# A change to a kernel

A Trainium2 kernel in Tile for eight cores. Each change is traced through the code before it is run; then its result is given, and at the end why.

## The inputs

From the reference program:

~~~python
kernel_name = 'mk_decoder_postln_d1_seqx_r4_9ede7a'
~~~

The reference program's inputs, by name, type and shape, before any split over the cores:

~~~text
x: bfloat16 [4, 512, 512]
fside_BxS2xS2_0: bfloat16 [4, 512, 512]
ctx_1024: bfloat16 [4, 512, 256]
L0_attn_Wq: bfloat16 [512, 512]
L0_attn_bq: bfloat16 [512]
L0_attn_Wk: bfloat16 [512, 512]
L0_attn_bk: bfloat16 [512]
L0_attn_Wv: bfloat16 [512, 512]
L0_attn_bv: bfloat16 [512]
L0_attn_Wg: bfloat16 [512, 512]
L0_attn_bg: bfloat16 [512]
L0_attn_Wo: bfloat16 [512, 512]
L0_attn_bo: bfloat16 [512]
L0_ffn_gate_w: bfloat16 [8, 512]
L0_ffn_w1: bfloat16 [1408, 512]
L0_ffn_w3: bfloat16 [1408, 512]
L0_ffn_w2: bfloat16 [512, 1408]
L0_ffn_a1: bfloat16 [8, 16, 512]
L0_ffn_b1: bfloat16 [8, 1408, 16]
L0_ffn_a3: bfloat16 [8, 16, 512]
L0_ffn_b3: bfloat16 [8, 1408, 16]
L0_ffn_a2: bfloat16 [8, 16, 1408]
L0_ffn_b2: bfloat16 [8, 512, 16]
~~~

## The kernel

This version passes the check below. Parts that the changes do not touch are left out, as marked.

~~~python
from contextlib import ExitStack, contextmanager
import numpy as np
import ml_dtypes
import concourse.bass as bass
from concourse import mybir
from concourse.libnrt import PhysicalAddress, get_dma_mask_from_physical, logical_to_physical_core_id
BF = mybir.dt.bfloat16
F32 = mybir.dt.float32
F16 = mybir.dt.float16
I32 = mybir.dt.int32
U32 = mybir.dt.uint32
ALU = mybir.AluOpType
ACTF = mybir.ActivationFunctionType
AX = mybir.AxisListType
ALL = ("core_a", "core_b", "hbm")
GROUPS = [list(range(8))]
EPS_Q = 1e-6
QOFF = 1536.0
def input_shard_spec():
    return {
        "x": (("core_a", "core_b"), "hbm", None),
        "fside_BxS2xS2_0": (("core_a", "core_b"), None, None),
# ... lines 23 to 33 left out
def _tables():
# ... lines 35 to 47 left out
    for h in range(2):
# ... lines 49 to 51 left out
        cc, sc = np.tile(c[:, perm].T, (4, 1)), np.tile(s[:, perm].T, (4, 1))
# ... lines 53 to 56 left out
    return consts, ranks
def kernel(tc, ins, outs):
    with ExitStack() as es:
        _body(tc, ins, outs, es)
def _route(arm, src, dst):
    s = logical_to_physical_core_id(src, arm.node_id_4)
    d = logical_to_physical_core_id(dst, arm.node_id_4)
    return PhysicalAddress.from_phys(d, node_id=arm.node_id_4), get_dma_mask_from_physical(s, d)
def _body(tc, ins, outs, es):
# ... lines 66 to 68 left out
    wk = es.enter_context(tc.sbuf_pool(name="wk", bufs=2))
    sa = early.enter_context(tc.sbuf_pool(name="sa", bufs=1))
    psp = early.enter_context(tc.psum_pool(name="ps", bufs=1))
    def T(shape, dt, name):
        return sb.tile(shape, dt, name=name)
    def A(shape, dt, name, tag=None, bufs=1):
        if tag is None:
            return sa.tile(shape, dt, name=name)
        return sa.tile(shape, dt, name=name, tag=tag, bufs=bufs)
    def bank(tag="b", bufs=4):
        return psp.tile([128, 512], F32, name="pf", tag=tag, bufs=bufs)
    def bank16(dt=BF, tag="t", bufs=2):
        return psp.tile([128, 512 if dt == F32 else 1024], dt, name="ph", tag=tag, bufs=bufs)
    V, S, P, G, SY = nc.vector, nc.scalar, nc.tensor, nc.gpsimd, nc.sync
# ... lines 83 to 91 left out
    for _ in range(5):
# ... lines 93 to 96 left out
    S.dma_start(out=cst[:], in_=consts_d[:, 0:128])
    cst2 = T([128, 384], BF, "cst2")
    ident = cst[:]
# ... lines 100 to 102 left out
    W = {}
    def load_w(nm, eng):
        W[nm] = A([128, 4, 512], BF, "W%s_n" % nm, "wn", 4)
        eng.dma_start(out=W[nm][:], in_=ins["L0_attn_W" + nm].rearrange("(a p) c -> p a c", p=128))
# ... lines 107 to 122 left out
    G.dma_start(out=brow[0:1, 1, :], in_=ins["L0_attn_bv"][:].unsqueeze(0))
    G.dma_start(out=bcol[:, 1, :], in_=ins["L0_attn_bg"][:].rearrange("(a p) -> p a", p=128))
    G.dma_start(out=brow[0:1, 2, :], in_=ins["L0_attn_bo"][:].unsqueeze(0))
# ... lines 126 to 128 left out
    w3_n = A([88, 8, 128], BF, "w3_n")
    SY.dma_start(out=w1_n[:], in_=ins["L0_ffn_w1"].rearrange("(a p) k -> p a k", p=88))
    SY.dma_start(out=w3_n[:], in_=ins["L0_ffn_w3"].rearrange("(a p) k -> p a k", p=88))
    w2_n = A([64, 1408], BF, "w2_n")
    SY.dma_start(out=w2_n[:], in_=ins["L0_ffn_w2"][:, :])
    a1_n = A([16, 2, 512], BF, "a1_n")
    SY.dma_start(out=a1_n[:, 0, :], in_=ins["L0_ffn_a1"][0])
    SY.dma_start(out=a1_n[:, 1, :], in_=ins["L0_ffn_a3"][0])
    a2_n = A([16, 1408], BF, "a2_n")
    SY.dma_start(out=a2_n[:], in_=ins["L0_ffn_a2"][0])
    bn = T([128, 26, 16], BF, "bn")
    G.dma_start(out=bn[:, 0:11], in_=ins["L0_ffn_b1"][0].rearrange("(a p) r -> p a r", p=128))
    G.dma_start(out=bn[:, 11:22], in_=ins["L0_ffn_b3"][0].rearrange("(a p) r -> p a r", p=128))
    G.dma_start(out=bn[:, 22:26], in_=ins["L0_ffn_b2"][0].rearrange("(a p) r -> p a r", p=128))
    evn = T([128, 8, 416], BF, "evn")
    fs_n = T([128, 4, 512], BF, "fs_n")
    SY.dma_start(out=fs_n[:], in_=ins["fside_BxS2xS2_0"][0].rearrange("(a p) c -> p a c", p=128))
    cx_n = T([128, 4, 256], BF, "cx_n")
    SY.dma_start(out=cx_n[:], in_=ins["ctx_1024"][0].rearrange("(a p) c -> p a c", p=128))
    gw_n = T([8, 512], BF, "gw_n")
    G.dma_start(out=gw_n[:], in_=ins["L0_ffn_gate_w"][:, :])
    pid_v = nc.vector.partition_id()
    pair0 = (pid_v // 2) * 2
    identf = T([128, 128], F32, "identf")
    V.tensor_copy(identf[:], ident)
    identh = T([128, 128], F16, "identh")
    V.tensor_copy(identh[:], ident)
    sel4 = T([4, 4, 128], BF, "sel4")
    V.tensor_copy(sel4[:], identf[0:4, 0:4].unsqueeze(2).to_broadcast([4, 4, 128]))
    iota8 = T([128, 8], F32, "iota8")
    G.iota(iota8[:], pattern=[[1, 8]], base=0, channel_multiplier=0, allow_small_or_imprecise_dtypes=True)
    epsc = T([128, 2], F32, "epsc")
    G.memset(epsc[:, 0:1], 1e-5)
    G.memset(epsc[:, 1:2], 1e-6)
    qoff = T([128, 2], F32, "qoff")
    G.memset(qoff[:, 0:1], QOFF)
    G.memset(qoff[:, 1:2], -QOFF)
    prev = A([128, 132], BF, "prev")
    nbg = A([128, 4], F32, "nbg")
    lnh = A([128, 1], F32, "lnh")
    G.memset(lnh[:], float(np.log(0.5)))
    bq = A([128, 4], F32, "bq")
    hmask = A([128, 1], F32, "hmask")
    @contextmanager
    def behind(*instructions):
        with ExitStack() as st:
            for i in instructions:
                st.enter_context(tc.issue_after(i.ins))
            yield
    def flat(ap):
        return ap.rearrange("p a b -> p (a b)")
    def gather(dst, srcs):
        with tc.collective(replica_groups=GROUPS, shared_outs=[dst], sems=1, stream="w") as cc:
            inc = sum(
                cc.remote_dma_broadcast_einops(o, i, remote_sem=cc.sems[0], repeat=pat) for o, i, pat in srcs
            )
            cc.wait_inc(cc.sems[0], inc, acquire=[dst])
    gather(evn[:], [(evn[:], bn[:].rearrange("p a r -> p (a r)"), "R p f -> S p R f")])
    xT = A([128, 4, 256], BF, "xT")
    ps = bank16()
    for ct in range(4):
        for tt in range(2):
            o = (ct * 2 + tt) * 128
            P.transpose(ps[:, o : o + 128], x_n[:, tt, ct * 128 : ct * 128 + 128], ident)
    V.tensor_copy(flat(xT[:]), ps[:])
    P.matmul(wps[:], onesb[:], warm[:], start=True, stop=True)
    WT = {}
    def transpose_w(nm, acts=(0, 1)):
        src = W[nm]
        WT[nm] = A([128, 4, 512], BF, "WT" + nm, "wt", 3)
        for c0 in (0, 2):
            ps = bank16()
            for c in range(2):
                for nt in range(4):
                    o = (c * 4 + nt) * 128
                    P.transpose(ps[:, o : o + 128], src[:, nt, (c0 + c) * 128 : (c0 + c + 1) * 128], ident)
            o, i = flat(WT[nm][:, c0 : c0 + 2, :]), ps[:]
            if nm == "q":
# ... lines 207 to 211 left out
    def evens_odds(ap):
        return ap.rearrange("p (m i two) -> p m two i", two=2, i=16)
    for tt in range(2):
        ps = bank()
# ... lines 216 to 221 left out
    def elu1(out, s, w):
        m = wk.tile([128, 512], BF, name="em")
        e = wk.tile([128, 512], BF, name="ee")
        r = wk.tile([128, 512], BF, name="er")
        V.tensor_scalar(m[:, 0:w], s, 0.0, None, ALU.min)
        S.activation(e[:, 0:w], m[:, 0:w], ACTF.Exp)
        V.tensor_scalar(r[:, 0:w], s, 0.0, None, ALU.max)
        V.tensor_tensor(out, r[:, 0:w], e[:, 0:w], ALU.add)
    for tt in range(2):
# ... lines 231 to 245 left out
    ps = bank("z", 1)
# ... lines 247 to 249 left out
        ps = bank()
# ... lines 251 to 257 left out
    for tt in range(2):
        ps = bank()
# ... lines 260 to 266 left out
        ps = bank()
# ... lines 268 to 283 left out
    st = A([128, 132], BF, "st")
    def spread(out, src):
        V.tensor_tensor(
            out.rearrange("p g (h e) -> p g h e", h=4),
            src.rearrange("p (g e) -> p g e", g=4).unsqueeze(2).to_broadcast([128, 4, 4, 32]),
            blk44,
            ALU.mult,
        )
    def k_of(tt, rows, g):
        return kf[0:rows, tt, g * 128 : g * 128 + 128]
# ... lines 294 to 303 left out
        ps = bank()
# ... lines 305 to 326 left out
        ps = bank()
# ... lines 328 to 336 left out
    PZ = A([128, 4, 128], BF, "PZ")
# ... lines 338 to 342 left out
    def fill(bank_, n, *instructions):
        with behind(*instructions):
            for _ in range(n):
                P.matmul(bank_, onesb[:], cst2[:, 0:256], start=True, stop=True)
    class Side:
        def __init__(self, src, nk, name):
            self.src, self.nk = src, nk
            self.wT = T([128, nk, 512], BF, name + "T")
            self.col = T([128, nk], F32, name + "c")
        def half(self, c0, **kw):
            ps = bank16(**kw)
            for c in range(2):
                for nt in range(4):
                    o = (c * 4 + nt) * 128
                    P.transpose(ps[:, o : o + 128], self.src[:, nt, (c0 + c) * 128 : (c0 + c + 1) * 128], ident)
            for c in range(2):
                V.tensor_reduce(self.col[:, c0 + c : c0 + c + 1], ps[:, c * 512 : c * 512 + 512], AX.X, ALU.max, apply_absolute_value=True)
            self.pending = (flat(self.wT[:, c0 : c0 + 2, :]), ps)
            V.tensor_scalar(self.col[:, c0 : c0 + 2], self.col[:, c0 : c0 + 2], EPS_Q, None, ALU.max)
            V.reciprocal(self.col[:, c0 : c0 + 2], self.col[:, c0 : c0 + 2])
        def keep(self):
            S.copy(self.pending[0], self.pending[1][:])
    evi = T([128, 26, 128], BF, "evi")
    for u in range(0, 26, 8):
        m = min(8, 26 - u)
        G.tensor_copy(
            evi[:, u : u + m].rearrange("p a (e r) -> p a e r", r=16),
            evn[:, :, u * 16 : (u + m) * 16].rearrange("p e (a r) -> p a e r", r=16),
        )
    side_f, side_c = Side(fs_n, 4, "f"), Side(cx_n, 2, "c")
    with behind(pz_last):
        side_f.half(0, tag="p", bufs=1)
    oT = A([128, 4, 256], BF, "oT")
    for g0 in (0, 2):
        pn, pd = bank(), bank()
        for z, pt in ((1, pd), (0, pn)):
            first = True
            for gi in range(2):
                g = g0 + gi
                for c in range(4):
                    P.matmul(
                        pt[:, gi * 256 + c * 64 : gi * 256 + c * 64 + 64],
                        Zblk[:, c, g, :] if z else Sblk[c][:, g, :],
                        qf[:, g, c * 64 : c * 64 + 64],
                        start=first,
                        stop=False,
                        skip_group_check=True,
                    )
                    first = False
            for gi in range(2):
                g = g0 + gi
                nmm = P.matmul(pt[:, gi * 256 : gi * 256 + 256], (PZ if z else Pblk)[:, g, :], qf[:, g, :], start=False, stop=gi == 1, skip_group_check=True)
        dd = wk.tile([128, 512], F32, name="dd")
        dn = wk.tile([128, 512], F32, name="dn")
        S.activation(dd[:], pd[:], ACTF.Ln, bias=epsc[:, 1:2])
        dlast = S.activation(dd[:], dd[:], ACTF.Exp, scale=-1.0, bias=lnh[:])
        V.scalar_tensor_tensor(dn[:], flat(ug[:, g0 : g0 + 2, :]), 1.0, pn[:], ALU.add, ALU.mult)
        olast = V.tensor_tensor(flat(oT[:, g0 : g0 + 2, :]), dn[:], dd[:], ALU.mult)
    with behind(dlast):
        side_f.keep()
    with behind(nmm, dlast):
        gwT = T([128, 4, 8], BF, "gwT")
        ps = bank16(tag="z", bufs=1)
        for kt in range(4):
            P.transpose(ps[:, kt * 8 : kt * 8 + 8], gw_n[:, kt * 128 : kt * 128 + 128], ident[0:8, 0:8])
        S.copy(flat(gwT[:]), ps[:, 0:32])
    with behind(nmm, olast):
        side_f.half(2, tag="t", bufs=2)
    with behind(dlast):
        side_f.keep()
    fill(bank("z", 1)[:, 0:256], 8, nmm)
    def stats(z):
        st6 = wk.tile([128, 6], F32, name="st6")
        mv = wk.tile([128, 2], F32, name="mv")
        V.bn_stats(st6[:], z)
        V.bn_aggr(mv[:], st6[:])
        return mv
    def layernorm(out, z):
        mv = stats(z)
        rs = wk.tile([128, 1], F32, name="rs")
        S.activation(rs[:], mv[:, 1:2], ACTF.Ln, bias=epsc[:, 0:1])
        last = S.activation(rs[:], rs[:], ACTF.Exp, scale=-0.5)
        V.tensor_scalar(out, z, mv[:, 0:1], rs[:], ALU.subtract, ALU.mult)
        return last
    x1b = T([128, 2, 512], BF, "x1b")
    po = [bank(), bank()]
    for tt in range(2):
        P.matmul(po[tt][:], onesb[0:1, :], brow[0:1, 2, :], start=True, stop=False)
        P.matmul(po[tt][:], ident, x_n[:, tt, :], start=False, stop=False)
    for c0 in (0, 2):
        for tt in range(2):
            for ct in (c0, c0 + 1):
                omm = P.matmul(po[tt][:], oT[:, ct, tt * 128 : tt * 128 + 128], WT["o"][:, ct, :], start=False, stop=ct == 3)
    for tt in range(2):
        last = layernorm(x1b[:, tt, :], po[tt][:])
    with behind(omm, last):
        pay = T([128, 2416], BF, "pay")
        for w, src in ((0, w1_n), (1, w3_n)):
            ps = bank16(tag="b", bufs=4)
            for a in range(8):
                P.transpose(ps[:, a * 88 : a * 88 + 88], src[:, a, :], ident[0:88, 0:88])
            S.copy(pay[:, w * 704 : w * 704 + 704], ps[:, 0:704])
        def fsplit(ap, j):
            v = ap.rearrange("p (a i) -> p a i", a=2)
            if j < 10:
                return v[:, j // 5, (j % 5) * 128 : (j % 5) * 128 + 128]
            return v[:, :, 640:704]
        w2t = A([64, 128], BF, "w2t")
        G.tensor_copy(w2t[:].rearrange("p (a i) -> p a i", a=2), fsplit(w2_n[:], 10))
        a2t = A([16, 128], BF, "a2t")
        G.tensor_copy(a2t[:].rearrange("p (a i) -> p a i", a=2), fsplit(a2_n[:], 10))
        ps = bank16(tag="p", bufs=1)
        for j in range(11):
            P.transpose(ps[:, j * 64 : j * 64 + 64], fsplit(w2_n[:], j) if j < 10 else w2t[:], ident[0:64, 0:64])
        S.copy(pay[:, 1408:2112], ps[:, 0:704])
        ps = bank16(tag="z", bufs=1)
        for w in range(2):
            for kt in range(4):
                o = (w * 4 + kt) * 16
                P.transpose(ps[:, o : o + 16], a1_n[:, w, kt * 128 : kt * 128 + 128], ident[0:16, 0:16])
        for j in range(11):
            o = 128 + j * 16
            P.transpose(ps[:, o : o + 16], fsplit(a2_n[:], j) if j < 10 else a2t[:], ident[0:16, 0:16])
        S.copy(pay[:, 2112:2416], ps[:, 0:304])
    ev = T([128, 8, 2416], BF, "ev")
    ev16 = T([128, 3328], BF, "ev16")
    early.close()
    late = es.enter_context(tc.sbuf_pool(name="sx", bufs=1, reuse_waits="tile"))
    wk2 = es.enter_context(tc.sbuf_pool(name="wk2", bufs=2, reuse_waits="tile"))
    mid = ExitStack()
    psp = mid.enter_context(tc.psum_pool(name="ps2", bufs=1, reuse_waits="tile"))
    def L(shape, dt, name):
        return late.tile(shape, dt, name=name)
    spare = bank("b", 4)[:, 0:256]
    def pair_max(col, n, name, aside=None):
        ps = bank16(F32, bufs=2)
        tp = P.transpose(ps[0:n, 0:128], col, identf[:])
        mine = L([n, 128], F32, name + "_mine")
        sent = V.tensor_copy(mine[:], ps[0:n, 0:128])
        every = T([n, 8, 128], F32, name + "_every")
        with tc.collective(replica_groups=GROUPS, shared_outs=[every[:]], sems=1, stream="s") as cc:
            inc = cc.remote_dma_broadcast_einops(every[:], mine[:], remote_sem=cc.sems[0], repeat="R p f -> S p R f")
            cc.wait_inc(cc.sems[0], inc, acquire=[every[:]])
        if aside is not None:
            with behind(tp, sent):
                aside()
        else:
            fill(bank("b", 4)[:, 0:256], 9, tp)
        two = every[:, bass.ds(pair0, 2), :]
        out = L([n, 128], F32, name + "_max")
        V.tensor_tensor(out[:], two[:, 0, :], two[:, 1, :], ALU.max)
        ps = bank16(F32, bufs=2)
        fill(bank("b", 4)[:, 0:256], 8, P.transpose(ps[:, 0:n], out[:], identf[0:n, 0:n]))
        return ps[:, 0:n], every
    def diag(cols, n, name, eng=None):
        d = L([128, n, 128], BF, name)
        for t in range(n):
            if eng is S:
                S.activation(d[:, t, :], ident, ACTF.Copy, scale=cols[:, t : t + 1])
                continue
            (eng or V).tensor_scalar(d[:, t, :], ident, cols[:, t : t + 1], None, ALU.mult)
        return d
    def smooth(amax, rw, n, name, table=None):
        q = L([128, n], F32, name + "_q")
        sb_ = L([128, 1, n], BF, name + "_sb")
        sf = L([128, 2, n], F32, name + "_sf")
        V.scalar_tensor_tensor(q[:], amax, EPS_Q, rw[:], ALU.max, ALU.mult)
        S.activation(q[:], q[:], ACTF.Ln)
        S.activation(q[:], q[:], ACTF.Exp, scale=0.5)
        if table:
            tc.keep_in_program_order(S.preload_act_table_set(table))
        V.tensor_scalar(sb_[:, 0, :], q[:], EPS_Q, None, ALU.max)
        V.tensor_copy(sf[:, 0, :], sb_[:, 0, :])
        ds = diag(sf[:, 0, :], n, name + "_ds")
        V.reciprocal(sf[:, 1, :], sf[:, 0, :])
        return ds, sf[:, 1, :]
    def quant_layer(name, xT_, wT, ds, r, nk, xqT, wqT):
        n = nk * 128
        mm = L([128, 6], F32, name + "mm")
        sc = L([128, 6], F32, name + "sc")
        iv = L([128, 6], F32, name + "iv")
        y = L([128, 6, n], F16, name + "y")
        yd = L([128, 6, n], BF, name + "yd")
        tiles = []
        nd = 6 if nk == 2 else 4
        xr = L([128, nk, 256], BF, name + "xr")
        def scaled(t):
            if t < 4:
                ps = bank("b", 4)
                for k in range(nk):
                    mm_ = P.matmul(ps[:, k * 128 : k * 128 + 128], wT[:, k, t * 128 : t * 128 + 128], ds[:, k, :], start=k == 0, stop=True, skip_group_check=True)
            else:
                ps = bank16(tag="w", bufs=2)
                for k in range(nk):
                    mm_ = P.transpose(ps[:, k * 128 : k * 128 + 128], xr[:, k, (t - 4) * 128 : (t - 4) * 128 + 128], ident)
            tiles.append(ps)
            V.tensor_reduce(mm[:, t : t + 1], ps[:, 0:n], AX.X, ALU.max, apply_absolute_value=True)
            return mm_
        def scales(a, b):
            V.tensor_scalar(sc[:, a:b], mm[:, a:b], EPS_Q, 1.0 / 127.0, ALU.max, ALU.mult)
            V.reciprocal(iv[:, a:b], sc[:, a:b])
            for t in range(a, b):
                if t < 4:
                    S.activation(y[:, t, :], tiles[t][:, 0:n], ACTF.Identity, bias=qoff[:, 0:1], scale=iv[:, t : t + 1])
                else:
                    V.tensor_scalar(y[:, t, :], tiles[t][:, 0:n], iv[:, t : t + 1], QOFF, ALU.mult, ALU.add)
                V.tensor_scalar(y[:, t, :], y[:, t, :], QOFF, -127.0, ALU.subtract, ALU.max)
                if t < nd:
                    V.tensor_scalar(yd[:, t, :], y[:, t, :], 127.0, sc[:, t : t + 1], ALU.min, ALU.mult)
        def turn(a, out, act, tag="t"):
            deq = a < nd
            ps = bank16(BF if deq else F16, tag=tag, bufs=2)
            pv_ = ps[:, 0 : nk * 256].rearrange("p (k t c) -> p k t c", k=nk, t=2)
            for t in range(2):
                for k in range(nk):
                    last = P.transpose(pv_[:, k, t, :], (yd if deq else y)[:, a + t, k * 128 : k * 128 + 128], ident if deq else identh[:])
            src = ps[:, 0 : nk * 256].rearrange("p (k c) -> p k c", k=nk)
            if not deq:
                return last, V.tensor_scalar(out, src, 127.0, None, ALU.min)
            return last, (S.copy if act else V.tensor_copy)(out, src)
        scaled(0)
        scaled(1)
        for k in range(nk):
            V.tensor_scalar(xr[:, k, :], xT_[:, k, :], r[:, k : k + 1], None, ALU.mult)
        scales(0, 2)
        scaled(2)
        scaled(3)
        scales(2, 4)
        scaled(4)
        fill(bank("t", 2)[:, 0:256], 10 if nk == 4 else 5, scaled(5))
        turn(0, wqT[:, :, 0:256], True)
        scales(4, 6)
        _, last_copy = turn(2, wqT[:, :, 256:512], True)
        last, _ = turn(4, xqT[:], False, "w")
        return sc[:, 4:6], last, last_copy
    def absmax_cols(col, pT):
        V.tensor_reduce(col, pT, AX.X, ALU.max, apply_absolute_value=True)
    axc = L([128, 2, 4], F32, "axc")
    x1T = L([128, 4, 256], BF, "x1T")
    for tt in range(2):
        ps = bank16(bufs=2)
        for ct in range(4):
            P.transpose(ps[:, ct * 128 : ct * 128 + 128], x1b[:, tt, ct * 128 : ct * 128 + 128], ident)
        pT = ps[:, 0:512].rearrange("p (a b) -> p a b", a=4)
        absmax_cols(axc[:, tt, :], pT)
        S.copy(x1T[:, :, tt * 128 : tt * 128 + 128], pT)
    axm = L([128, 4], F32, "axm")
    V.tensor_tensor(axm[:], axc[:, 0, :], axc[:, 1, :], ALU.max)
    aT_seen = L([1, 1], F32, "seen")
    def turn16(u):
        m = min(8, 26 - u * 8)
        ps = bank16(tag="w", bufs=2)
        for j in range(m):
            P.transpose(ps[:, j * 128 : j * 128 + 128], evi[:, u * 8 + j, :], ident)
        S.copy(ev16[:, u * 1024 : u * 1024 + m * 128], ps[:, 0 : m * 128])
    def beside():
        turn16(0)
    ax, ax_every = pair_max(axm[:], 4, "ax", beside)
    seen = G.tensor_copy(aT_seen[:], ax_every[0:1, 0, 0:1])
    with tc.issue_after(seen.ins):
        gather(ev[:], [(ev[q * 32 : q * 32 + 32], pay[q * 32 : q * 32 + 32, :], "R p f -> S p R f") for q in range(4)])
    ds, rs_ = smooth(ax, side_f.col, 4, "s1", "silu_and_others")
    xqT = L([128, 4, 256], BF, "xqT")
    wqT = L([128, 4, 512], BF, "wqT")
    xs, last_turn, last_copy = quant_layer("q1", x1T, side_f.wT, ds, rs_, 4, xqT, wqT)
    with behind(last_turn, last_copy):
        side_c.half(0, tag="w", bufs=2)
        side_c.keep()
    aT = L([128, 2, 256], BF, "aT")
    aac = L([128, 2, 2], F32, "aac")
    for tt in range(2):
        ps = bank("b", 4)
        for ct in range(4):
            hmm = P.matmul(ps[:], xqT[:, ct, tt * 128 : tt * 128 + 128], wqT[:, ct, :], start=ct == 0, stop=ct == 3)
        sg = wk2.tile([128, 256], F32, name="sg")
        hsilu = S.activation(sg[:], ps[:, 0:256], ACTF.Silu, scale=xs[:, tt : tt + 1])
        aN = wk2.tile([128, 256], BF, name="aN")
        V.scalar_tensor_tensor(aN[:], ps[:, 256:512], xs[:, tt : tt + 1], sg[:], ALU.mult, ALU.mult)
        ps = bank16(bufs=2)
        for it in range(2):
            tp_am = P.transpose(ps[:, it * 128 : it * 128 + 128], aN[:, it * 128 : it * 128 + 128], ident)
        pT = ps[:, 0:256].rearrange("p (a b) -> p a b", a=2)
        absmax_cols(aac[:, tt, :], pT)
        cp_am = S.copy(aT[:, :, tt * 128 : tt * 128 + 128], pT)
    tc.keep_in_program_order(S.preload_act_table_set("natural_log_exp_and_others"))
    with behind(hmm, hsilu):
        turn16(1)
    fill(bank("b", 4)[:, 0:256], 6, hmm)
    aam = L([128, 2], F32, "aam")
    V.tensor_tensor(aam[:], aac[:, 0, :], aac[:, 1, :], ALU.max)
    am, _ = pair_max(aam[:], 2, "am")
    ds2, rs2 = smooth(am, side_c.col, 2, "s2")
    aqT = L([128, 2, 256], BF, "aqT")
    cqT = L([128, 2, 512], BF, "cqT")
    _, _, last_copy = quant_layer("q2", aT, side_c.wT, ds2, rs2, 2, aqT, cqT)
    x2b = L([128, 2, 512], BF, "x2b")
    x2T = L([128, 4, 256], BF, "x2T")
    pz2 = [bank("b", 4), bank("b", 4)]
    for tt in range(2):
        P.matmul(pz2[tt][:], ident, x1b[:, tt, :], start=True, stop=False)
    for tt in range(2):
        for it in range(2):
            mm2 = P.matmul(pz2[tt][:], aqT[:, it, tt * 128 : tt * 128 + 128], cqT[:, it, :], start=False, stop=it == 1)
    for tt in range(2):
        layernorm(x2b[:, tt, :], pz2[tt][:])
        if tt:
            tc.keep_in_program_order(S.preload_act_table_set("silu_and_others"))
        ps = bank16(bufs=2)
        for ct in range(4):
            P.transpose(ps[:, ct * 128 : ct * 128 + 128], x2b[:, tt, ct * 128 : ct * 128 + 128], ident)
        (S.copy if tt else V.tensor_copy)(x2T[:, :, tt * 128 : tt * 128 + 128], ps[:, 0:512].rearrange("p (a b) -> p a b", a=4))
    with behind(mm2, last_copy):
        turn16(2)
        turn16(3)
    fill(bank("b", 4)[:, 0:256], 12, mm2)
    evk = ev[:].rearrange("p (a k) f -> p a k f", a=2)
    wt10 = L([128, 2, 4, 128], BF, "wt10")
    for w in range(2):
        G.tensor_copy(wt10[:, w].rearrange("p k (a i) -> p k a i", a=2), evk[:, :, :, w * 704 + 640 : w * 704 + 704].rearrange("p a k i -> p k a i"))
    bt10 = L([128, 2, 128], BF, "bt10")
    for w in range(2):
        G.tensor_copy(bt10[:, w].rearrange("p (a i) -> p a i", a=2), fsplit(ev16[:, w * 1408 : w * 1408 + 1408], 10))
    aT13 = L([128, 8, 128], BF, "aT13")
    G.tensor_copy(aT13[:].rearrange("p k (e r) -> p k e r", r=16), ev[:, :, 2112:2240].rearrange("p e (k r) -> p k e r", r=16))
    aT2 = L([128, 11, 128], BF, "aT2")
    G.tensor_copy(aT2[:].rearrange("p k (e r) -> p k e r", r=16), ev[:, :, 2240:2416].rearrange("p e (k r) -> p k e r", r=16))
    def w13T(w, j, kt):
        if j < 10:
            o = w * 704 + (j % 5) * 128
            return evk[:, j // 5, kt, o : o + 128]
        return wt10[:, w, kt, :]
    def w2T(j):
        return ev[:, :, 1408 + j * 64 : 1408 + j * 64 + 64]
    def b13T(w, j):
        if j < 10:
            return fsplit(ev16[:, w * 1408 : w * 1408 + 1408], j)
        return bt10[:, w, :]
    mid.close()
    psp = es.enter_context(tc.psum_pool(name="ps3", bufs=1, reuse_waits="tile"))
    def bank16(bufs=1):
        return psp.tile([128, 1024], BF, name="ph", tag="t", bufs=1)
    mask2 = L([128, 2, 2, 128], BF, "mask2")
    wrows = L([128, 2, 2, 128], BF, "wrows")
    um = L([128, 2, 2, 2, 128], BF, "um")
    du = L([128, 2, 2, 128], BF, "du")
    def route(tt):
        x2t = x2T[:, :, tt * 128 : tt * 128 + 128]
        pl = bank("y", 2)
        for kt in range(4):
            P.matmul(pl[:, 0:8], x2t[:, kt, :], gwT[:, kt, :], start=kt == 0, stop=kt == 3)
        yield
        mx = L([128, 8], F32, "mx%d" % tt)
        ix = L([128, 8], U32, "ix%d" % tt)
        ixf = L([128, 2], F32, "ixf%d" % tt)
        V.max(mx[:], pl[:, 0:8])
        V.max_index(ix[:], mx[:], pl[:, 0:8])
        V.tensor_copy(ixf[:], ix[:, 0:2])
        ohx = L([128, 2, 8, 16], BF, "ohx%d" % tt)
        pm = bank16()
        for s in range(2):
            V.tensor_scalar(ohx[:, s], iota8[:].unsqueeze(2).to_broadcast([128, 8, 16]), ixf[:, s : s + 1], 2.0, ALU.is_equal, ALU.mult)
            P.transpose(pm[:, s * 128 : s * 128 + 128], ohx[:, s].rearrange("p a b -> p (a b)"), ident)
        S.copy(flat(mask2[:, tt]), pm[:, 0:256])
        pu = bank("v", 2)
        for w in range(2):
            for kt in range(4):
                P.matmul(pu[:, w * 128 : w * 128 + 128], aT13[:, w * 4 + kt, :], x2t[:, kt, :], start=kt == 0, stop=kt == 3)
        ww = L([128, 2], F32, "ww%d" % tt)
        V.tensor_tensor(ww[:, 1:2], mx[:, 0:1], mx[:, 1:2], ALU.subtract)
        S.activation(ww[:, 1:2], ww[:, 1:2], ACTF.Tanh, scale=0.5)
        for s in range(2):
            V.tensor_tensor(
                um[:, tt, s], pu[:, 0:256].rearrange("p (w t) -> p w t", w=2), mask2[:, tt, s, :].unsqueeze(1).to_broadcast([128, 2, 128]), ALU.mult
            )
        V.tensor_scalar(ww[:, 0:1], ww[:, 1:2], 0.5, 0.5, ALU.mult, ALU.add)
        V.tensor_scalar(ww[:, 1:2], ww[:, 1:2], -0.5, 0.5, ALU.mult, ALU.add)
        wwx = L([128, 2, 128], BF, "wwx%d" % tt)
        V.tensor_copy(wwx[:], ww[:].unsqueeze(2).to_broadcast([128, 2, 128]))
        pm = bank16()
        for s in range(2):
            P.transpose(pm[:, s * 128 : s * 128 + 128], wwx[:, s, :], ident)
        S.copy(flat(wrows[:, tt]), pm[:, 0:256])
        V.tensor_tensor(du[:, tt], um[:, tt, 1], um[:, tt, 0], ALU.subtract)
    pairs = [(0, 1), (2, 3), (4, 5), (6, 7), (8, 9), (10,)]
    steps = [(tt, jp) for tt in range(2) for jp in pairs]
    st_ = {}
    def H(i):
        tt, jp = steps[i]
        n = len(jp)
        hh = bank("h", 3)
        hv = hh[:, 0 : n * 256].rearrange("p (w j t) -> p w j t", w=2, j=n)
        first = True
        for jj, j in enumerate(jp):
            for w in range(2):
                for kt in range(4):
                    P.matmul(hv[:, w, jj, :], w13T(w, j, kt), x2T[:, kt, tt * 128 : tt * 128 + 128], start=first, stop=False, skip_group_check=True)
                    first = False
        st_[i] = (hh, hv)
    def B(i):
        tt, jp = steps[i]
        hh, hv = st_[i]
        n = len(jp)
        for jj, j in enumerate(jp):
            for w in range(2):
                P.matmul(hv[:, w, jj, :], b13T(w, j), um[:, tt, 0, w, :], start=False, stop=True, skip_group_check=True)
    def DU(i):
        tt, jp = steps[i]
        hh, hv = st_[i]
        n = len(jp)
        act = wk2.tile([128, 2, 2, 128], BF, name="act", bufs=3)
        asum = wk2.tile([128, 2, 128], BF, name="asum", bufs=3)
        for s in range(2):
            if s:
                for jj, j in enumerate(jp):
                    for w in range(2):
                        P.matmul(hv[:, w, jj, :], b13T(w, j), du[:, tt, w, :], start=False, stop=True, skip_group_check=True)
            sl = wk2.tile([128, 2, 128], BF, name="sl%d" % s, bufs=2)
            S.activation(sl[:, 0:n, :], hv[:, 0], ACTF.Silu)
            V.tensor_tensor(sl[:, 0:n, :], sl[:, 0:n, :], wrows[:, tt, s, :].unsqueeze(1).to_broadcast([128, n, 128]), ALU.mult)
            V.tensor_tensor(act[:, 0:n, s, :], sl[:, 0:n, :], hv[:, 1], ALU.mult)
        (V if n == 1 or i == len(steps) - 2 else G).tensor_tensor(asum[:, 0:n, :], act[:, 0:n, 0, :], act[:, 0:n, 1, :], ALU.add)
        st_[i] = (act, asum)
    acc = {}
    def Y(i):
        tt, jp = steps[i]
        act, asum = st_[i]
        if tt not in acc:
            acc[tt] = (bank("y", 2), bank("v", 2))
            P.matmul(acc[tt][0][:], ident, x2b[:, tt, :], start=True, stop=False)
        py, pv = acc[tt]
        for jj, j in enumerate(jp):
            P.matmul(pv[:, 0:256], aT2[:, j, :], flat(act[:, jj]), start=j == 0, stop=j == 10)
            P.matmul(py[:], asum[:, jj, :], w2T(j), start=False, stop=False)
    on = L([128, 2, 512], BF, "on")
    oes = [late.tile([128, 8, 512], BF, name="oe%d" % tt) for tt in range(2)]
    of = outs[0].rearrange("b (h a p) c -> p (b h) a c", p=128, a=2)
    pid_out = nc.sync.partition_id()
    def deliver(tt):
        oe = oes[tt]
        with tc.collective(replica_groups=GROUPS, shared_outs=[oe[:]], sems=1, stream="o%d" % tt) as cc:
            for arm in tc.SwitchCoreId([mybir.EngineType.Pool], n=128):
                rank = arm.logical % 8
                plans = [_route(arm, arm.logical - rank + r, arm.logical - rank) for r in range(8)]
                pa, mask = plans[rank]
                cc.remote_dma(
                    oe[:, rank, :], on[:, tt, :], remote_sem=cc.sems[0], pid=pa.pnc, routing_id=pa.rid, dma_engine_mask=mask
                )
                if rank == 0:
                    cc.wait_inc(cc.sems[0], sum(m.bit_count() for _, m in plans), acquire=[oe[:]])
        with tc.If(pid_out == 0):
            SY.dma_start(out=of[:, :, tt, :], in_=oe[:])
    def finish(tt):
        py, pv = acc[tt]
        vm = L([128, 2, 128], BF, "vm%d" % tt)
        V.tensor_tensor(vm[:], pv[:, 0:256].rearrange("p (s t) -> p s t", s=2), mask2[:, tt], ALU.mult)
        vms = L([128, 128], BF, "vms%d" % tt)
        V.tensor_tensor(vms[:], vm[:, 0, :], vm[:, 1, :], ALU.add)
        P.matmul(py[:], vms[:], ev16[:, 2816:3328], start=False, stop=True)
        z = py
        mv = stats(z[:])
        if tt:
            rs = wk2.tile([128, 1], F32, name="rs3")
            S.activation(rs[:], mv[:, 1:2], ACTF.Ln, bias=epsc[:, 0:1])
            S.activation(rs[:], rs[:], ACTF.Exp, scale=-0.5)
            V.tensor_scalar(on[:, tt, :], z[:], mv[:, 0:1], rs[:], ALU.subtract, ALU.mult)
            return
        u = L([128, 4], F32, "u%d" % tt)
        V.tensor_scalar(u[:, 0:1], mv[:, 1:2], 1e-5, None, ALU.add)
        ui = u[:].bitcast(I32)
        V.tensor_scalar(ui[:, 1:2], ui[:, 0:1], 1, None, ALU.arith_shift_right)
        V.tensor_scalar(ui[:, 1:2], ui[:, 1:2], -1.0, 1597463007.0, ALU.mult, ALU.add)
        for _ in range(3):
            V.tensor_tensor(u[:, 2:3], u[:, 1:2], u[:, 1:2], ALU.mult)
            V.scalar_tensor_tensor(u[:, 2:3], u[:, 2:3], -0.5, u[:, 0:1], ALU.mult, ALU.mult)
            V.scalar_tensor_tensor(u[:, 1:2], u[:, 2:3], 1.5, u[:, 1:2], ALU.add, ALU.mult)
        V.tensor_scalar(on[:, tt, :], z[:], mv[:, 0:1], u[:, 1:2], ALU.subtract, ALU.mult)
    n = len(steps)
    r0, r1 = route(0), route(1)
    next(r0)
    H(0)
    next(r0, None)
    H(1)
    B(0)
    for i in range(n):
        if i + 2 < n:
            H(i + 2)
        if i + 1 < n:
            B(i + 1)
        DU(i)
        if i < 2:
            next(r1, None)
        if i + 1 == n:
            tc.keep_in_program_order(S.preload_act_table_set("natural_log_exp_and_others"))
        if i >= 1:
            Y(i - 1)
            if i - 1 == 5:
                finish(0)
                deliver(0)
    Y(n - 1)
# ... lines 842 to 844 left out
~~~

## The check

Each version is built for the chip and then run in the instruction-level simulator with its race detector on. The run must end, and the outputs must be finite and agree with the reference within bounds. A version can fail by a data race, a semaphore race, a deadlock, NaN or inf, wrong values, a read of memory that it has not written, or a refusal by the build. The simulator fills memory that was never written with NaN and refuses most reads of bytes that still belong to an earlier tile. Tile gives a tile its slot at its first write; tiles of one tag take their slots in the order in which the code first writes them, while other ready work may be reordered; a deadlock over slots is found when the kernel is built.

## Change 1, to the kernel above

~~~diff
--- before.py
+++ after.py
@@ -8,6 +8,7 @@
 F32 = mybir.dt.float32
 F16 = mybir.dt.float16
 I32 = mybir.dt.int32
+I8 = mybir.dt.int8
 U32 = mybir.dt.uint32
 ALU = mybir.AluOpType
 ACTF = mybir.ActivationFunctionType
@@ -398,6 +399,7 @@
         dlast = S.activation(dd[:], dd[:], ACTF.Exp, scale=-1.0, bias=lnh[:])
         V.scalar_tensor_tensor(dn[:], flat(ug[:, g0 : g0 + 2, :]), 1.0, pn[:], ALU.add, ALU.mult)
         olast = V.tensor_tensor(flat(oT[:, g0 : g0 + 2, :]), dn[:], dd[:], ALU.mult)
+    tc.keep_in_program_order(S.preload_act_table_set("silu_and_others"))
     with behind(dlast):
         side_f.keep()
     with behind(nmm, dlast):
@@ -417,13 +419,17 @@
         V.bn_stats(st6[:], z)
         V.bn_aggr(mv[:], st6[:])
         return mv
-    def layernorm(out, z):
+    def rsqrt(mv, name):
+        rs = wk.tile([128, 2], F32, name=name)
+        G.tensor_scalar(rs[:, 0:1], mv[:, 1:2], 1e-5, -0.5, ALU.add, ALU.pow)
+        return rs
+    def layernorm(out, z, act):
         mv = stats(z)
-        rs = wk.tile([128, 1], F32, name="rs")
-        S.activation(rs[:], mv[:, 1:2], ACTF.Ln, bias=epsc[:, 0:1])
-        last = S.activation(rs[:], rs[:], ACTF.Exp, scale=-0.5)
-        V.tensor_scalar(out, z, mv[:, 0:1], rs[:], ALU.subtract, ALU.mult)
-        return last
+        rs = rsqrt(mv, "rs")
+        if not act:
+            return V.tensor_scalar(out, z, mv[:, 0:1], rs[:, 0:1], ALU.subtract, ALU.mult)
+        V.scalar_tensor_tensor(rs[:, 1:2], mv[:, 0:1], -1.0, rs[:, 0:1], ALU.mult, ALU.mult)
+        return S.activation(out, z, ACTF.Identity, bias=rs[:, 1:2], scale=rs[:, 0:1])
     x1b = T([128, 2, 512], BF, "x1b")
     po = [bank(), bank()]
     for tt in range(2):
@@ -434,7 +440,7 @@
             for ct in (c0, c0 + 1):
                 omm = P.matmul(po[tt][:], oT[:, ct, tt * 128 : tt * 128 + 128], WT["o"][:, ct, :], start=False, stop=ct == 3)
     for tt in range(2):
-        last = layernorm(x1b[:, tt, :], po[tt][:])
+        last = layernorm(x1b[:, tt, :], po[tt][:], tt)
     with behind(omm, last):
         pay = T([128, 2416], BF, "pay")
         for w, src in ((0, w1_n), (1, w3_n)):
@@ -502,26 +508,22 @@
                 continue
             (eng or V).tensor_scalar(d[:, t, :], ident, cols[:, t : t + 1], None, ALU.mult)
         return d
-    def smooth(amax, rw, n, name, table=None):
+    def smooth(amax, rw, n, name):
         q = L([128, n], F32, name + "_q")
         sb_ = L([128, 1, n], BF, name + "_sb")
         sf = L([128, 2, n], F32, name + "_sf")
         V.scalar_tensor_tensor(q[:], amax, EPS_Q, rw[:], ALU.max, ALU.mult)
-        S.activation(q[:], q[:], ACTF.Ln)
-        S.activation(q[:], q[:], ACTF.Exp, scale=0.5)
-        if table:
-            tc.keep_in_program_order(S.preload_act_table_set(table))
-        V.tensor_scalar(sb_[:, 0, :], q[:], EPS_Q, None, ALU.max)
+        root = G.tensor_scalar(sb_[:, 0, :], q[:], 0.5, EPS_Q, ALU.pow, ALU.max)
         V.tensor_copy(sf[:, 0, :], sb_[:, 0, :])
         ds = diag(sf[:, 0, :], n, name + "_ds")
         V.reciprocal(sf[:, 1, :], sf[:, 0, :])
-        return ds, sf[:, 1, :]
+        return ds, sf[:, 1, :], root
     def quant_layer(name, xT_, wT, ds, r, nk, xqT, wqT):
         n = nk * 128
         mm = L([128, 6], F32, name + "mm")
         sc = L([128, 6], F32, name + "sc")
         iv = L([128, 6], F32, name + "iv")
-        y = L([128, 6, n], F16, name + "y")
+        y = L([128, 6, n], I8, name + "y")
         yd = L([128, 6, n], BF, name + "yd")
         tiles = []
         nd = 6 if nk == 2 else 4
@@ -542,28 +544,26 @@
             V.tensor_scalar(sc[:, a:b], mm[:, a:b], EPS_Q, 1.0 / 127.0, ALU.max, ALU.mult)
             V.reciprocal(iv[:, a:b], sc[:, a:b])
             for t in range(a, b):
-                if t < 4:
-                    S.activation(y[:, t, :], tiles[t][:, 0:n], ACTF.Identity, bias=qoff[:, 0:1], scale=iv[:, t : t + 1])
+                if t < 5:
+                    S.activation(y[:, t, :], tiles[t][:, 0:n], ACTF.Copy, scale=iv[:, t : t + 1])
                 else:
-                    V.tensor_scalar(y[:, t, :], tiles[t][:, 0:n], iv[:, t : t + 1], QOFF, ALU.mult, ALU.add)
-                V.tensor_scalar(y[:, t, :], y[:, t, :], QOFF, -127.0, ALU.subtract, ALU.max)
+                    V.tensor_scalar(y[:, t, :], tiles[t][:, 0:n], iv[:, t : t + 1], None, ALU.mult)
                 if t < nd:
-                    V.tensor_scalar(yd[:, t, :], y[:, t, :], 127.0, sc[:, t : t + 1], ALU.min, ALU.mult)
+                    V.tensor_scalar(yd[:, t, :], y[:, t, :], -127.0, sc[:, t : t + 1], ALU.max, ALU.mult)
+                else:
+                    V.tensor_scalar(yd[:, t, :], y[:, t, :], -127.0, None, ALU.max)
         def turn(a, out, act, tag="t"):
-            deq = a < nd
-            ps = bank16(BF if deq else F16, tag=tag, bufs=2)
+            ps = bank16(tag=tag, bufs=2)
             pv_ = ps[:, 0 : nk * 256].rearrange("p (k t c) -> p k t c", k=nk, t=2)
             for t in range(2):
                 for k in range(nk):
-                    last = P.transpose(pv_[:, k, t, :], (yd if deq else y)[:, a + t, k * 128 : k * 128 + 128], ident if deq else identh[:])
+                    last = P.transpose(pv_[:, k, t, :], yd[:, a + t, k * 128 : k * 128 + 128], ident)
             src = ps[:, 0 : nk * 256].rearrange("p (k c) -> p k c", k=nk)
-            if not deq:
-                return last, V.tensor_scalar(out, src, 127.0, None, ALU.min)
             return last, (S.copy if act else V.tensor_copy)(out, src)
         scaled(0)
         scaled(1)
         for k in range(nk):
-            V.tensor_scalar(xr[:, k, :], xT_[:, k, :], r[:, k : k + 1], None, ALU.mult)
+            S.activation(xr[:, k, :], xT_[:, k, :], ACTF.Copy, scale=r[:, k : k + 1])
         scales(0, 2)
         scaled(2)
         scaled(3)
@@ -588,7 +588,6 @@
         S.copy(x1T[:, :, tt * 128 : tt * 128 + 128], pT)
     axm = L([128, 4], F32, "axm")
     V.tensor_tensor(axm[:], axc[:, 0, :], axc[:, 1, :], ALU.max)
-    aT_seen = L([1, 1], F32, "seen")
     def turn16(u):
         m = min(8, 26 - u * 8)
         ps = bank16(tag="w", bufs=2)
@@ -598,10 +597,9 @@
     def beside():
         turn16(0)
     ax, ax_every = pair_max(axm[:], 4, "ax", beside)
-    seen = G.tensor_copy(aT_seen[:], ax_every[0:1, 0, 0:1])
-    with tc.issue_after(seen.ins):
+    ds, rs_, root = smooth(ax, side_f.col, 4, "s1")
+    with behind(root):
         gather(ev[:], [(ev[q * 32 : q * 32 + 32], pay[q * 32 : q * 32 + 32, :], "R p f -> S p R f") for q in range(4)])
-    ds, rs_ = smooth(ax, side_f.col, 4, "s1", "silu_and_others")
     xqT = L([128, 4, 256], BF, "xqT")
     wqT = L([128, 4, 512], BF, "wqT")
     xs, last_turn, last_copy = quant_layer("q1", x1T, side_f.wT, ds, rs_, 4, xqT, wqT)
@@ -624,14 +622,13 @@
         pT = ps[:, 0:256].rearrange("p (a b) -> p a b", a=2)
         absmax_cols(aac[:, tt, :], pT)
         cp_am = S.copy(aT[:, :, tt * 128 : tt * 128 + 128], pT)
-    tc.keep_in_program_order(S.preload_act_table_set("natural_log_exp_and_others"))
     with behind(hmm, hsilu):
         turn16(1)
     fill(bank("b", 4)[:, 0:256], 6, hmm)
     aam = L([128, 2], F32, "aam")
     V.tensor_tensor(aam[:], aac[:, 0, :], aac[:, 1, :], ALU.max)
     am, _ = pair_max(aam[:], 2, "am")
-    ds2, rs2 = smooth(am, side_c.col, 2, "s2")
+    ds2, rs2, root2 = smooth(am, side_c.col, 2, "s2")
     aqT = L([128, 2, 256], BF, "aqT")
     cqT = L([128, 2, 512], BF, "cqT")
     _, _, last_copy = quant_layer("q2", aT, side_c.wT, ds2, rs2, 2, aqT, cqT)
@@ -644,9 +641,7 @@
         for it in range(2):
             mm2 = P.matmul(pz2[tt][:], aqT[:, it, tt * 128 : tt * 128 + 128], cqT[:, it, :], start=False, stop=it == 1)
     for tt in range(2):
-        layernorm(x2b[:, tt, :], pz2[tt][:])
-        if tt:
-            tc.keep_in_program_order(S.preload_act_table_set("silu_and_others"))
+        last_ln = layernorm(x2b[:, tt, :], pz2[tt][:], tt)
         ps = bank16(bufs=2)
         for ct in range(4):
             P.transpose(ps[:, ct * 128 : ct * 128 + 128], x2b[:, tt, ct * 128 : ct * 128 + 128], ident)
@@ -658,14 +653,18 @@
     evk = ev[:].rearrange("p (a k) f -> p a k f", a=2)
     wt10 = L([128, 2, 4, 128], BF, "wt10")
     for w in range(2):
-        G.tensor_copy(wt10[:, w].rearrange("p k (a i) -> p k a i", a=2), evk[:, :, :, w * 704 + 640 : w * 704 + 704].rearrange("p a k i -> p k a i"))
+        with behind(root2):
+            G.tensor_copy(wt10[:, w].rearrange("p k (a i) -> p k a i", a=2), evk[:, :, :, w * 704 + 640 : w * 704 + 704].rearrange("p a k i -> p k a i"))
     bt10 = L([128, 2, 128], BF, "bt10")
     for w in range(2):
-        G.tensor_copy(bt10[:, w].rearrange("p (a i) -> p a i", a=2), fsplit(ev16[:, w * 1408 : w * 1408 + 1408], 10))
+        with behind(root2, last_ln):
+            G.tensor_copy(bt10[:, w].rearrange("p (a i) -> p a i", a=2), fsplit(ev16[:, w * 1408 : w * 1408 + 1408], 10))
     aT13 = L([128, 8, 128], BF, "aT13")
-    G.tensor_copy(aT13[:].rearrange("p k (e r) -> p k e r", r=16), ev[:, :, 2112:2240].rearrange("p e (k r) -> p k e r", r=16))
+    with behind(root2):
+        G.tensor_copy(aT13[:].rearrange("p k (e r) -> p k e r", r=16), ev[:, :, 2112:2240].rearrange("p e (k r) -> p k e r", r=16))
     aT2 = L([128, 11, 128], BF, "aT2")
-    G.tensor_copy(aT2[:].rearrange("p k (e r) -> p k e r", r=16), ev[:, :, 2240:2416].rearrange("p e (k r) -> p k e r", r=16))
+    with behind(root2):
+        G.tensor_copy(aT2[:].rearrange("p k (e r) -> p k e r", r=16), ev[:, :, 2240:2416].rearrange("p e (k r) -> p k e r", r=16))
     def w13T(w, j, kt):
         if j < 10:
             o = w * 704 + (j % 5) * 128
@@ -760,7 +759,8 @@
             S.activation(sl[:, 0:n, :], hv[:, 0], ACTF.Silu)
             V.tensor_tensor(sl[:, 0:n, :], sl[:, 0:n, :], wrows[:, tt, s, :].unsqueeze(1).to_broadcast([128, n, 128]), ALU.mult)
             V.tensor_tensor(act[:, 0:n, s, :], sl[:, 0:n, :], hv[:, 1], ALU.mult)
-        (V if n == 1 or i == len(steps) - 2 else G).tensor_tensor(asum[:, 0:n, :], act[:, 0:n, 0, :], act[:, 0:n, 1, :], ALU.add)
+        if i + 1 < len(steps):
+            (V if n == 1 or i == len(steps) - 2 else G).tensor_tensor(asum[:, 0:n, :], act[:, 0:n, 0, :], act[:, 0:n, 1, :], ALU.add)
         st_[i] = (act, asum)
     acc = {}
     def Y(i):
@@ -770,6 +770,11 @@
             acc[tt] = (bank("y", 2), bank("v", 2))
             P.matmul(acc[tt][0][:], ident, x2b[:, tt, :], start=True, stop=False)
         py, pv = acc[tt]
+        if i + 1 == len(steps):
+            for sl in range(2):
+                P.matmul(pv[:, sl * 128 : sl * 128 + 128], aT2[:, 10, :], act[:, 0, sl], start=False, stop=True, skip_group_check=True)
+                P.matmul(py[:], act[:, 0, sl], w2T(10), start=False, stop=False)
+            return
         for jj, j in enumerate(jp):
             P.matmul(pv[:, 0:256], aT2[:, j, :], flat(act[:, jj]), start=j == 0, stop=j == 10)
             P.matmul(py[:], asum[:, jj, :], w2T(j), start=False, stop=False)
@@ -794,28 +799,16 @@
     def finish(tt):
         py, pv = acc[tt]
         vm = L([128, 2, 128], BF, "vm%d" % tt)
-        V.tensor_tensor(vm[:], pv[:, 0:256].rearrange("p (s t) -> p s t", s=2), mask2[:, tt], ALU.mult)
-        vms = L([128, 128], BF, "vms%d" % tt)
-        V.tensor_tensor(vms[:], vm[:, 0, :], vm[:, 1, :], ALU.add)
-        P.matmul(py[:], vms[:], ev16[:, 2816:3328], start=False, stop=True)
-        z = py
-        mv = stats(z[:])
+        for sl in range(2):
+            V.tensor_tensor(vm[:, sl], pv[:, sl * 128 : sl * 128 + 128], mask2[:, tt, sl], ALU.mult)
+            P.matmul(py[:], vm[:, sl], ev16[:, 2816:3328], start=False, stop=sl == 1)
+        mv = stats(py[:])
+        rs = rsqrt(mv, "rs3")
         if tt:
-            rs = wk2.tile([128, 1], F32, name="rs3")
-            S.activation(rs[:], mv[:, 1:2], ACTF.Ln, bias=epsc[:, 0:1])
-            S.activation(rs[:], rs[:], ACTF.Exp, scale=-0.5)
-            V.tensor_scalar(on[:, tt, :], z[:], mv[:, 0:1], rs[:], ALU.subtract, ALU.mult)
-            return
-        u = L([128, 4], F32, "u%d" % tt)
-        V.tensor_scalar(u[:, 0:1], mv[:, 1:2], 1e-5, None, ALU.add)
-        ui = u[:].bitcast(I32)
-        V.tensor_scalar(ui[:, 1:2], ui[:, 0:1], 1, None, ALU.arith_shift_right)
-        V.tensor_scalar(ui[:, 1:2], ui[:, 1:2], -1.0, 1597463007.0, ALU.mult, ALU.add)
-        for _ in range(3):
-            V.tensor_tensor(u[:, 2:3], u[:, 1:2], u[:, 1:2], ALU.mult)
-            V.scalar_tensor_tensor(u[:, 2:3], u[:, 2:3], -0.5, u[:, 0:1], ALU.mult, ALU.mult)
-            V.scalar_tensor_tensor(u[:, 1:2], u[:, 2:3], 1.5, u[:, 1:2], ALU.add, ALU.mult)
-        V.tensor_scalar(on[:, tt, :], z[:], mv[:, 0:1], u[:, 1:2], ALU.subtract, ALU.mult)
+            V.scalar_tensor_tensor(rs[:, 1:2], mv[:, 0:1], -1.0, rs[:, 0:1], ALU.mult, ALU.mult)
+            S.activation(on[:, tt, 256:512], py[:, 256:512], ACTF.Identity, bias=rs[:, 1:2], scale=rs[:, 0:1])
+        w = 256 if tt else 512
+        V.tensor_scalar(on[:, tt, 0:w], py[:, 0:w], mv[:, 0:1], rs[:, 0:1], ALU.subtract, ALU.mult)
     n = len(steps)
     r0, r1 = route(0), route(1)
     next(r0)
@@ -831,8 +824,6 @@
         DU(i)
         if i < 2:
             next(r1, None)
-        if i + 1 == n:
-            tc.keep_in_program_order(S.preload_act_table_set("natural_log_exp_and_others"))
         if i >= 1:
             Y(i - 1)
             if i - 1 == 5:
~~~

### Trace

1. The hunks in order.
- `I8` is a new dtype name.
- A `silu_and_others` preload follows the oT loop.
- `rsqrt` and `layernorm(out, z, act)`: `rs` in pool `wk` becomes [128,2] F32, written by `G` with `pow`; for `act` the normalisation runs on `S`.
- `smooth`: Ln/Exp become one `G` `pow` into bf16 `sb_`, returning `root`.
- `quant_layer`: `y` goes from F16 to I8, the QOFF rounding goes, `yd` covers all six t, `turn` uses only bf16, and `xr` moves to `S`.
- `aT_seen` is removed; the `ev` gather goes behind `root`, after `smooth`.
- The later preloads are removed.
- `G` copies of wt10, bt10, aT13 and aT2 go behind `root2`, bt10 also behind `last_ln`.
- The last step drops `asum`; `Y` has a special branch.
- `finish`: two vm matmuls, `rsqrt`, and for tt=1 a split between `S` and `V`.

2. New names. `last_ln` is assigned in the x2b loop; its last value (tt=1) is an `S.activation`. `root` and `root2` come from `smooth`, whose two callers both unpack three values. `layernorm` has two callers, both passing `tt`. Removed names `seen` and `aT_seen` have no printed reader left. `qoff` and `identh` are written and no longer read in the quantiser, which harms nothing.

3. Activation tables. Are any Ln or Exp calls left after the new preload? Printed uses are `elu1` and the `dd` lines, both earlier; layernorm, smooth and finish no longer use them. Remaining functions are Copy, Identity, Silu and Tanh. The Trainium skill's ScalarE page says cheap functions sit in every set as filler. Silu and Tanh were already both used after the old code's preload of this set, with no other preload between. Were the scheduler to move an Exp past the preload, that same page says a compiler pass puts a load before every activation that needs one.

4. `rsqrt`. `mv` comes from `wk`, SBUF, written by `bn_aggr`. `G` reads `mv[:, 1:2]`, computes (var + 1e-5)^-0.5 and writes `rs[:, 0:1]`; no operand is in PSUM, which GpSimd could not reach. The base is positive, so no NaN arises. For act=0 only column 0 is read. For act=1 `V` writes column 1 as -mean·rs before `S` reads it: z·rs - mean·rs is the same normalisation. The cross-engine edges G to V to S are dependencies on `rs`, which Tile tracks. Pool `wk` was entered on `es`, judging by its line `wk = es.enter_context(...)`, so `early.close()` does not end it; `stats` already used it in `finish`. Whether `pow` is permitted on `G` is not stated by the Trainium skill; nothing printed forbids it.

5. `smooth`. q = max(amax, EPS_Q)·rw; rw is a reciprocal of a value at least EPS_Q, so q > 0. Then max(q^0.5, EPS_Q) goes to bf16 `sb_`: the same value the old Exp(0.5·Ln) path gave, rounded once. `V.tensor_copy(sf[:, 0, :], sb_[:, 0, :])` reads it after `G` through a tracked dependency.

6. Quantiser values. For each row |v|·iv reaches 127 within a few fp32 ulps, so the I8 write holds -127..127 after rounding; 127.00001 rounds to 127. Does the conversion round to nearest? The old code obtained that by adding 1536 in F16, where the step is 1. The Trainium skill does not state the rounding of a float-to-int8 write. Truncation would shift each value by up to one step and would put the result at risk; this stays a residual doubt. The upper clamp at 127 is lost but not needed at these magnitudes; the lower clamp remains in `yd`.

7. Its consumers, run for q1 (nk=4, n=512, nd=4). t=0..3: `S` writes `y`, `V` writes `yd` = max(y,-127)·sc. t=4: `S` reads the PSUM tile from tag `w`; t=5: `V`. Both `yd` are plain integers, exact in bf16. `turn(4, ..., "w")` transposes `yd[:,4]` and `yd[:,5]` with `ident` into bf16 [128,1024]: k=4 × t=2 × 128 = 1024 columns, 2048 bytes, one bank. The output dtype equals the input dtype, and each run is 128 bf16, an even aligned count. For q2 nd=6, so t=4,5 are dequantised there, as before. All of `yd[:,0:6]` is written before `turn` reads it. The `y` tile shrinks by 6·n bytes, so space eases.

8. `xr` on `S`: Copy with a [128,1] scale. Its write precedes `scaled(4)`, which transposes it. `S` does these before `scales(0,2)`; scales needs `V` reductions only, so there is no cycle.

9. Gather order. `behind(root)` puts the gather's Pool instructions after `root`. `root` needs q from `V`, which needs `ax`, which comes after the stream "s" wait and two transposes. None of those needs `ev`. Could peers starve? Ready signals are exempt from `issue_after`, and the stream "s" exchange before `root` needs nothing of this gather. `pay` is written before. The edge is therefore acyclic.

10. `G` copies after `root2`. wt10 reads `ev` after the acquired gather; `root2` needs am and never `ev`. `last_ln` is on `S` while the bt10 copies are on `G`, so that edge adds nothing for them; `ev16` is still ordered by tracked reads of `turn16` writes. If wt10 goes ahead of layernorm's `G` pow, Pool only waits for the gather, already sent: slower, not stuck.

11. The last step, i=11, jp=(10,), tt=1. `asum` is a tile() call with no write and no read; a slot is given at first write, so none is consumed. In `Y(11)`: pv columns 0:128 and 128:256 receive aT2[:,10]·act[:,0,sl], equal to the former 256-wide matmul; start=False after i=6 opened the group with j==0. py receives act[:,0,0] and act[:,0,1] separately, the sum `asum` carried. Both slots of `act` are written in `DU(11)`. Step 5, also jp=(10,), keeps the `V` asum because 6 < 12; step 10 keeps `V`.

12. `finish`. vm[:,0] and vm[:,1] are separate stationary [128,128] operands with the same right side, so the linear sum is unchanged. stop falls on sl==1. `V` multiplies pv in a `v` bank while `P` writes py in a `y` bank. For tt=1 `S` reads py 256:512 and `V` reads py 0:256: one bank and two engines, which the PSUM page says raises `PSUM_COLLISION` even for reads of disjoint columns. Both reads are of one tile, and Tile's bank tracking serialises two engines in one bank of a tensor. Together they cover 512 columns of `on[:,1]`; tt=0 uses w=512. The delivery of tt=1 is in lines left out.

13. Weighing. No certain fault was found. The riskiest new access is the split read of `py` by `S` and `V`, closed by Tile's same-bank serialisation. Remaining doubts are int8 rounding (F) and `pow` on `G` (H). The forecast is that this version passes.

Verdict before the run: it passes the check (chance of passing: 77 in 100).

### Result

The version was refused by the build.

~~~text
AssertionError: tensor_scalar on nc.gpsimd: op0=add and op1=pow must each be one of bypass, add, subtract, mult, max, min, is_equal, is_gt, is_ge, is_le, is_lt, the Pool engine's TENSOR_SCALAR op set (neuron-cc: NCC_IXCG966 "Instruction engine check failed (Pool)"; a bit-vector op pair is a Vector-engine-only form there, NCC_IBIR766). not_equal and the bit-vector ops run on nc.vector.tensor_scalar; divide, pow, mod and abs_max on neither engine's tensor_scalar
~~~

## Trying a fix

The build stops at a `tensor_scalar` on `nc.gpsimd` with `op0=add and op1=pow`. That pair is `rsqrt`'s `G.tensor_scalar(rs[:, 0:1], mv[:, 1:2], 1e-5, -0.5, ALU.add, ALU.pow)`, set off by the first `layernorm` call. The message lists the Pool set, which lacks `pow`, and adds that `pow` runs on neither engine's `tensor_scalar`, so moving the line to `V` cannot help. `smooth` has the same slip with `ALU.pow, ALU.max`, for both callers. This repair is to supply (var + 1e-5)^-0.5 and q^0.5 without `pow` and without the removed Ln/Exp tables. The shift, seed and three Newton steps that `finish(0)` used before the change do this on `V`; q times its reciprocal root gives the square root. `root` must stay a `G` instruction, because `behind(root)` orders only its own engine.

~~~diff
--- before.py
+++ after.py
@@ -420,7 +420,17 @@
         V.bn_aggr(mv[:], st6[:])
         return mv
+    def newton(u, n):
+        r, x, t = u[:, 0:n], u[:, n : 2 * n], u[:, 2 * n : 3 * n]
+        ui = u[:].bitcast(I32)
+        V.tensor_scalar(ui[:, 0:n], ui[:, n : 2 * n], 1, None, ALU.arith_shift_right)
+        V.tensor_scalar(ui[:, 0:n], ui[:, 0:n], -1.0, 1597463007.0, ALU.mult, ALU.add)
+        for _ in range(3):
+            V.tensor_tensor(t, r, r, ALU.mult)
+            V.scalar_tensor_tensor(t, t, -0.5, x, ALU.mult, ALU.mult)
+            V.scalar_tensor_tensor(r, t, 1.5, r, ALU.add, ALU.mult)
     def rsqrt(mv, name):
-        rs = wk.tile([128, 2], F32, name=name)
-        G.tensor_scalar(rs[:, 0:1], mv[:, 1:2], 1e-5, -0.5, ALU.add, ALU.pow)
+        rs = wk.tile([128, 3], F32, name=name)
+        V.tensor_scalar(rs[:, 1:2], mv[:, 1:2], 1e-5, None, ALU.add)
+        newton(rs, 1)
         return rs
     def layernorm(out, z, act):
@@ -513,6 +523,9 @@
         sb_ = L([128, 1, n], BF, name + "_sb")
         sf = L([128, 2, n], F32, name + "_sf")
-        V.scalar_tensor_tensor(q[:], amax, EPS_Q, rw[:], ALU.max, ALU.mult)
-        root = G.tensor_scalar(sb_[:, 0, :], q[:], 0.5, EPS_Q, ALU.pow, ALU.max)
+        nw = L([128, 3 * n], F32, name + "_nw")
+        V.scalar_tensor_tensor(nw[:, n : 2 * n], amax, EPS_Q, rw[:], ALU.max, ALU.mult)
+        newton(nw, n)
+        V.tensor_tensor(q[:], nw[:, 0:n], nw[:, n : 2 * n], ALU.mult)
+        root = G.tensor_scalar(sb_[:, 0, :], q[:], EPS_Q, None, ALU.max)
         V.tensor_copy(sf[:, 0, :], sb_[:, 0, :])
         ds = diag(sf[:, 0, :], n, name + "_ds")
~~~

No `pow` remains, and the one Pool operation left in `smooth` is `max`, which the message lists. Both bases are positive, and the seed sequence already ran in the passing kernel. The new tiles take 12 bytes per partition in `rsqrt` and 48 or 24 in `smooth`, while `y` shrinks. The refusal may have hidden a second fault: the int8 rounding of `y`, Copy with a column scale on `S`, or the unwritten `asum`. These weigh more than the helper. Chance of passing: 77 in 100.

The patched version stopped with an error in the simulator.

~~~text
concourse.bass_interp.WorkerFailure: Worker process crashed during simulation: 1 (exit code 1), 2 (exit code 1), 3 (exit code 1), 4 (exit code 1), 5 (exit code 1), 6 (exit code 1), 7 (exit code 1), 8 (exit code 1)
Worker 1 raised RuntimeError: Attempt to read from psum tensor pf_1868 but that data is in the middle of an accumulation group.
(The other workers' errors are in this exception's `raised`, and on stderr.)
~~~

### A second try, on top of the first

The `pow` refusal is gone: the build completes, so that first cause and its patch held, and a second fault that the refusal hid now shows. Worker 1 reads `pf_1868`, a tile from `bank`, in the middle of an accumulation group. The message does not name the reader; the likely one is `finish(1)` on `pv`. `Y(6)` opens the group over `pv[:, 0:256]` with `start=True` and the group check on. The change's branch for `i=11` ends it only with two 128-column matmuls under `skip_group_check=True`. If those do not end the tracked group, the `vm` products read an open one. The banks of `H` and `B` skip the check from start to stop; `pv` mixes the forms. The repair is one checked matmul over the same 256 columns, as `Y(5)` uses. The two `py` matmuls still replace `asum`.

~~~diff
--- before.py
+++ after.py
@@ -785,6 +785,6 @@
         py, pv = acc[tt]
         if i + 1 == len(steps):
+            P.matmul(pv[:, 0:256], aT2[:, 10, :], flat(act[:, 0]), start=False, stop=True)
             for sl in range(2):
-                P.matmul(pv[:, sl * 128 : sl * 128 + 128], aT2[:, 10, :], act[:, 0, sl], start=False, stop=True, skip_group_check=True)
                 P.matmul(py[:], act[:, 0, sl], w2T(10), start=False, stop=False)
             return
~~~

The group on `pv` now opens and closes over the same 256 columns with the check on, the form that `Y(5)` already uses, so `finish(1)` should read a closed group. The sums are the same 256 columns, and no tile or slot is added. The risk is that `pf_1868` was another bank, or that the int8 conversion, which the stopped run may not have judged, gives values out of bounds. Chance of passing: 80 in 100.

The patched version passed the check.

The run confirms that both faults are gone for the check: the second patch changed only the `Y` branch, so `pf_1868` was that `pv` bank. It does not tell whether the 128-column width or `skip_group_check=True` left the group open, and the patched version was not run on a chip. The first patch removes the `pow` that the build refused. The second forms the same sums in the same columns, so it only satisfies the simulator's tracking of the group. Together they give up the split of the last `pv` matmul and move the roots' arithmetic from `G` to `V`; the split `vm` and `py` matmuls stay.

## Why change 1 failed

The rule comes from the build's message: an ALU op must be in the op set of that instruction on that engine, and `pow` is in neither engine's `tensor_scalar`. Before the change every root used `ACTF.Ln` and `ACTF.Exp`, or in `finish(0)` the Newton steps, so the rule was never met.

The second rule comes from the simulator: a group opened by a checked matmul must be closed, as its tracking counts it, before its data is read. Before the change `stop=j == 10` closed `pv` with the check on and over the same columns. In the new branch neither held. This is bookkeeping over flags: by the Trainium skill's page on PSUM, the flag that marks the last matmul has no observable effect on hardware.

On a chip. The build refuses this version, so no program exists and nothing reaches a chip.

The trace in hindsight. Step 4 wrote of `pow` on `G` that "nothing printed forbids it", and then treated that as legality. Step 5 met `pow` again and checked its value and the order of its reader, but not whether the instruction takes it. Step 13 did list "`pow` on `G` (H)", but as a leftover doubt below the pass.

The printed code gave a warning, not a proof: no printed line before the change used `pow` on any engine. The list of ops that decides it stands only in the message.

Step 11 compared the sums of the two `pv` halves with the wide matmul and looked at `start`, but not at how the checked group would be closed. The first run's refusal hid that second fault.

What step 12 says of the tt=1 reads of `py`, closed by Tile's serialisation, agrees with the pass of the patched version. So do the int8 lines that step 6 doubted: neither patch touches them.

To carry over. When a change gives an engine's `tensor_scalar` an ALU op that the kernel has not used in that instruction on that engine, check that instruction's own op set for that engine; here `pow` is in neither the Pool nor the Vector set. When it splits the last matmul of a PSUM group, check also that the simulator's tracking counts the group as closed before it is read; one checked matmul over the columns that the group was opened on is a form shown here to pass.
